# A change to a kernel

A Trainium2 kernel in Tile. Each change is traced through the code before it is run; then its result is given, and at the end why.

## The inputs

From the reference program:

~~~python
kernel_name = 'mk_xattn_ffn_d2_seqx_r4_8e1316'
~~~

The reference program's inputs, by name, type and shape:

~~~text
x: float32 [16, 112, 256]
ctx_1024: float32 [16, 375, 256]
mask_1x1xSxS2_ff0: float32 [1, 1, 112, 375]
mask_BxS_bk1: bool [16, 112]
L0_xattn_wq: float32 [256, 256]
L0_xattn_wk: float32 [256, 256]
L0_xattn_wv: float32 [256, 256]
L0_xattn_wo: float32 [256, 256]
L0_ffn_wr: float32 [8, 256]
L0_ffn_w1: float32 [8, 256, 1024]
L0_ffn_b1: float32 [8, 1024]
L0_ffn_w2: float32 [8, 1024, 256]
L0_ffn_b2: float32 [8, 256]
L1_ffn_gate_w: float32 [256, 8]
L1_ffn_w1: float32 [8, 256, 1024]
L1_ffn_w2: float32 [8, 1024, 256]
L1_ffn_w3: float32 [8, 256, 1024]
~~~

## The kernel

This version passes the check below. Parts that the changes do not touch are left out, as marked.

~~~python
from contextlib import ExitStack
import concourse.bass as bass
import concourse.tile as tile
from concourse import mybir
from concourse.masks import make_identity
from concourse._compat import with_exitstack
F32 = mybir.dt.float32
I32 = mybir.dt.int32
U32 = mybir.dt.uint32
U8 = mybir.dt.uint8
AF = mybir.ActivationFunctionType
ALU = mybir.AluOpType
AX = mybir.AxisListType
PSUM = bass.MemoryType.PSUM
DRAM = bass.MemoryType.DRAM
B, S, S2, D = 16, 112, 375, 256
H, HD = 16, 16
E, F = 8, 1024
KC = D // 128
FC = F // 128
NK, KT = 3, 125
T = B * S
TOP_K = 2
CAP = max(8, int(max(1, T * TOP_K // E) * 1.25))
NJ = CAP // S
ROWS = E * CAP
FULL = T
# ... lines 28 to 34 stand in the diff
JITTER2 = 0.02
assert CAP == NJ * S and S2 == NK * KT and CAP1 == 5 * ST and (FULL - CAP1) % (3 * ST) == 0
@with_exitstack
def xattn_ffn_kernel(ctx: ExitStack, tc: tile.TileContext, a: dict, out: bass.AP):
    nc = tc.nc
    const = ctx.enter_context(tc.tile_pool(name="const", bufs=1))
    dram = ctx.enter_context(tc.tile_pool(name="dram", bufs=1, space=DRAM))
    wpool = ctx.enter_context(tc.tile_pool(name="wpool", bufs=2))
    small = ctx.enter_context(tc.tile_pool(name="small", bufs=2))
    ident = const.tile([128, 128], F32, name="ident")
    make_identity(nc, ident)
    ones = const.tile([S, S], F32, name="ones")
    nc.gpsimd.memset(ones, 1.0)
    before = const.tile([S, S], F32, name="before")
    nc.gpsimd.affine_select(
        out=before, in_=ones, pattern=[[1, S]], compare_op=ALU.is_gt, fill=0.0, base=0, channel_multiplier=-1
    )
    iota8 = const.tile([S, E], F32, name="iota8")
# ... lines 53 to 66 stand in the diff
    bias1 = const.tile([S, B], F32, name="bias1")
    wrT = const.tile([128, KC, E], F32, name="wrT")
    gw = const.tile([128, KC, E], F32, name="gw")
    b1T = const.tile([128, E, FC], F32, name="b1T")
    mults = const.tile([S, B, TOP_K], F32, name="mults")
    dest1 = const.tile([S, B, TOP_K], I32, name="dest1")
    macc1 = const.tile([S, B + 1, E], F32, name="macc1")
    nc.gpsimd.memset(macc1[:, 0, :], 0.0)
    most = const.tile([1, 1], I32, name="most")
    def w_in(src, e, name, pool=wpool):
        t = pool.tile([128, KC, F], F32, tag="w", name=f"{name}_{e}")
        nc.sync.dma_start(out=t, in_=src[e].rearrange("(k p) f -> p k f", p=128))
        return t
    def w_out(src, e, name, pool=wpool):
# ... lines 81 to 86 stand in the diff
        nc.vector.bn_aggr(out=mv[:, j, :], in_=st)
# ... lines 88 to 94 stand in the diff
        for _ in range(3):
            nc.gpsimd.tensor_tensor(t, r, r, ALU.mult)
            nc.gpsimd.tensor_tensor(t, t, v, ALU.mult)
            nc.gpsimd.tensor_scalar(t, t, -0.5, 1.5, ALU.mult, ALU.add)
# ... lines 99 to 106 stand in the diff
        for k in range(KC):
# ... lines 108 to 121 stand in the diff
            iota8.unsqueeze(1).unsqueeze(1).to_broadcast(full),
            num.unsqueeze(3).to_broadcast(full),
            ALU.is_equal,
# ... lines 125 to 131 stand in the diff
        return m
    def places(psum, tag, acc, t0, oh, m, n):
# ... lines 134 to 142 stand in the diff
    def scatter(name, slots, rows, src):
        inst = nc.gpsimd.indirect_dma_start(
            out=slots[:, :], out_offset=bass.IndirectOffsetOnAxis(ap=rows, axis=0), in_=src, in_offset=None
        ).ins
        if scattered[name]:
            tc.declare_no_dep(inst, group=name, reason="other rows")
# ... lines 149 to 159 stand in the diff
    c_T = [cpool.tile([128, KC, S2], F32, name=f"cT_{b}") for b in range(B)]
    with tc.tile_pool(name="aw", bufs=1) as aw, tc.tile_pool(name="ap", bufs=2) as ap, tc.tile_pool(
        name="ps_sc", bufs=4, space=PSUM
    ) as ps_sc, tc.tile_pool(name="ps_t", bufs=3, space=PSUM) as ps_t, tc.tile_pool(
        name="ps_av", bufs=1, space=PSUM
    ) as ps_av:
        wq = aw.tile([128, KC, D], F32, name="wq")
        wk = aw.tile([128, KC, D], F32, name="wk")
        wv = aw.tile([128, KC, D], F32, name="wv")
        wo = aw.tile([128, KC, D], F32, name="wo")
# ... lines 170 to 176 stand in the diff
            nc.sync.dma_start(out=c_nat[b], in_=a["ctx_1024"][b].rearrange("(c p) d -> p c d", p=KT))
        def load_x(b0, n):
            nc.sync.dma_start(out=x[:, b0 : b0 + n, :], in_=a["x"][b0 : b0 + n].rearrange("b s d -> s b d"))
        def load_w(q, t, n):
            q.dma_start(out=t, in_=a[f"L0_xattn_{n}"].rearrange("(k p) f -> p k f", p=128))
        load_c(0)
        load_w(nc.scalar, wk, "wk")
        load_x(0, 2)
        load_w(nc.scalar, wq, "wq")
        load_w(nc.sync, wv, "wv")
        nc.sync.dma_start(out=nmask, in_=a["mask_1x1xSxS2_ff0"][0, 0])
# ... lines 188 to 197 left out
        load_c(3)
        nc.sync.dma_start(out=wr_nat, in_=a["L0_ffn_wr"])
        nc.sync.dma_start(out=gw, in_=a["L1_ffn_gate_w"].rearrange("(k p) e -> p k e", p=128))
        nc.sync.dma_start(out=b1_nat, in_=a["L0_ffn_b1"].rearrange("e (k p) -> (e k) p", p=128))
        load_c(4)
        nc.sync.dma_start(out=mrow, in_=a["mask_BxS_bk1"])
        load_c(5)
        load_x(8, 4)
        for b in range(6, B):
            load_c(b)
# ... lines 208 to 223 stand in the diff
        band = ap.tile([128, 2, 4, HD], F32, tag="raw", name="band", bufs=1)
        nc.vector.tensor_copy(band, ident.rearrange("q (i p d) -> q p i d", i=4, p=2))
# ... lines 226 to 232 stand in the diff
            return ps_t.tile([128, 512], F32, tag="t", name=name)
        def context_T(b):
            for k in range(KC):
                ps = bank("ps_c")
                for c in range(NK):
                    nc.tensor.transpose(
                        ps[:, c * KT : (c + 1) * KT], c_nat[b][:, c, k * 128 : (k + 1) * 128], ident[:KT, :KT]
                    )
                if k:
                    nc.vector.tensor_copy(c_T[b][:, k, :], ps[:, :S2])
                else:
                    nc.scalar.copy(c_T[b][:, k, :], ps[:, :S2])
        def key_T(b, c):
            if c == 0:
                kTs[b] = ap.tile([128, KC, S2], F32, tag="kT", name="kT")
            ps = bank("ps_k")
            for k in range(KC):
                nc.tensor.matmul(
                    ps[:, :S2], wk[:, k, c * 128 : (c + 1) * 128], c_T[b][:, k, :], start=(k == 0), stop=(k == KC - 1)
                )
            nc.scalar.copy(kTs[b][:, c, :], ps[:, :S2])
# ... lines 254 to 268 left out
        def layer_norm1(g):
            mv = small.tile([S, QB, 2], F32, tag="mv1", name="mv1")
# ... lines 271 to 273 left out
        def normed1(g):
            mv, rstd = xn1[g]
# ... lines 276 to 285 left out
        def query_T(g):
            xnT = qTs[g]
            qT = qTs[g] = ap.tile([128, 2, KC, QB * S], F32, tag="qT", name="qT")
# ... lines 289 to 296 left out
            nc.scalar.activation(qT[:, 0], src, AF.Copy, scale=par[:, 0:1])
            nc.vector.tensor_scalar(qT[:, 1], src, par[:, 1:2], None, ALU.mult)
        def queries_first(b):
            raw = raws.pop(b)
            ps = bank("ps_r")
            for n in range(NG):
                nc.tensor.transpose(ps[:S, n * 128 : (n + 1) * 128], raw[:, n, :], ident)
            src = ps[:S, :].rearrange("s (n i w) -> s n i w", n=NG, i=4)
            rs = small.tile([S, NG, 4, 1], F32, tag="rs", name="rs")
            nc.vector.reciprocal(rs, src[:, :, :, HD : HD + 1])
            o = ap.tile([S, NG, 4, HD], F32, tag="o", name="o", bufs=1)
            nc.vector.tensor_tensor(o, src[:, :, :, 0:HD], rs.to_broadcast([S, NG, 4, HD]), ALU.mult)
            raws[b] = o
        def heads_first(b):
            o = raws.pop(b).rearrange("s n i d -> s (n i d)")
            oTs[b] = ap.tile([128, KC, S], F32, tag="oT", name="oT", bufs=1)
            ps = bank("ps_u")
            for k in range(KC):
                nc.tensor.transpose(ps[:, k * S : (k + 1) * S], o[:, k * 128 : (k + 1) * 128], ident[:S, :S])
            nc.scalar.copy(oTs[b], ps[:, : KC * S].rearrange("p (k s) -> p k s", k=KC))
        def output(b):
            oT = oTs.pop(b)
            ps = bank("ps_o")
# ... lines 320 to 325 stand in the diff
        def normed2(b):
            mv, rstd = xn2[b]
            xn2[b] = normed(ap, mv, rstd, 0, x[:, b, :], "xn2", 6)
        def routing_T(b):
            xTs[b] = ap.tile([128, KC, S], F32, tag="xT", name="xT", bufs=1)
            ps = bank("ps_xT")
            for k in range(KC):
                nc.tensor.transpose(ps[:, k * S : (k + 1) * S], xn2[b][:, k * 128 : (k + 1) * 128], ident[:S, :S])
            nc.scalar.copy(xTs[b], ps[:, : KC * S].rearrange("p (k s) -> p k s", k=KC))
        def logits(b):
# ... lines 336 to 342 stand in the diff
                nc.tensor.matmul(ps[:S, :E], xT[:, k, :], wrT[:, k, :], start=(k == 0), stop=(k == KC - 1))
            nc.vector.tensor_copy(lgs[g][:, b - t0, :], ps[:S, :E])
# ... lines 345 to 371 stand in the diff
            qT, kT = qTs[b // QB], kTs[b]
            q0 = (b % QB) * S
            ps = []
            for i in range(4):
                r = slice(32 * i, 32 * i + 32)
                t = ps_sc.tile([S, S2], F32, tag="sc", name="ps_s")
                nc.tensor.matmul(t, qT[r, p, c, q0 : q0 + S], kT[r, c, :], start=True, stop=True)
                ps.append(t)
            return ps, small.tile([S, 4], F32, tag="nmx", name="nmx"), []
        def least(got, i):
            ps, nmx, ss = got
            s = ap.tile([S, S2], F32, tag="s", name="s", bufs=8)
            nc.vector.tensor_tensor_reduce(
                out=s, in0=ps[i], in1=nmask, scale=1.0, scalar=BIG, op0=ALU.add, op1=ALU.min,
                accum_out=nmx[:, i : i + 1],
            )
            ss.append(s)
        def exps(got, i):
            nc.scalar.activation(got[2][i], got[2][i], AF.Exp, bias=got[1][:, i : i + 1], scale=-1.0)
        def turn(k, got, c):
            pt = bank("ps_at")
            for i, s in enumerate(got[2]):
                nc.tensor.transpose(pt[:KT, i * S : (i + 1) * S], s[:, c * KT : (c + 1) * KT], ident[:S, :S])
            aT = ap.tile([KT, 4, S], F32, tag="aT", name="aT", bufs=4)
            src = pt[:KT, : 4 * S].rearrange("k (i s) -> k i s", i=4)
            if c == 1:
                nc.vector.tensor_copy(aT, src)
            else:
                nc.scalar.copy(aT, src)
            turned[k, c] = aT
        def weigh(k, c):
            b, n = divmod(k, NG)
            aT = turned.pop((k, c))
            if b not in avs:
                avs[b] = ps_av.tile([128, NG, S], F32, tag="av", name="av")
            for i in range(4):
                h = 8 * (n // 2) + 2 * i + n % 2
                nc.tensor.matmul(
                    avs[b][32 * i : 32 * i + 32, n, :],
                    vs[b % 2][:, c, h, :],
                    aT[:, i, :],
                    start=(c == 0),
                    stop=(c == NK - 1),
                )
            if n == NG - 1 and c == NK - 1:
                raws[b] = ap.tile([128, NG, S], F32, tag="raw", name="raw", bufs=1)
                nc.scalar.copy(raws[b], avs.pop(b))
        def small_T():
            mrow_f = ap.tile([B, S], F32, tag="raw", name="mrow_f", bufs=1)
# ... lines 421 to 427 stand in the diff
            nc.vector.tensor_copy(wrT, psr[:, : KC * E].rearrange("p (k e) -> p k e", e=E))
            psb = bank("psb")
            nc.tensor.transpose(psb[:, : E * FC], b1_nat, ident[: E * FC, : E * FC])
            nc.vector.tensor_copy(b1T, psb[:, : E * FC].rearrange("p (e k) -> p e k", k=FC))
        STEPS = NG * B
        beside = {}
        def put(step, place, f, *args):
            beside.setdefault((step, place), []).append((f, args))
        for b in range(B):
            if b:
                at = NG * (b - 1)
                put(at, 0, context_T, b)
                put(at + 1, 0, key_T, b, 0)
                put(at + 1, 2, value, b, 2, 1)
                put(at + 2, 0, key_T, b, 1)
                if b % QB == 0:
                    put(at - 3, 2, layer_norm1, b // QB)
                    put(at - 1, 0, normed1, b // QB)
                    put(at, 2, query_n, b // QB)
                    put(at + 3, 0, query_T, b // QB)
                put(at + 3, 1, value, b, 0, 2)
            at = NG * b
# ... lines 450 to 455 left out
        for g, (t0, n) in enumerate(GROUPS):
            at = NG * (t0 + n - 1) + 12
# ... lines 458 to 460 left out
        engines = {mybir.EngineType.PE, mybir.EngineType.Activation, mybir.EngineType.DVE}
        with tc.manual_schedule(engines=engines):
# ... lines 463 to 473 left out
            for step in range(max(at for at, _ in beside) + 1):
# ... lines 475 to 487 left out
                if now:
                    exps(got, 1)
                    least(got, 2)
                    least(got, 3)
                back = 2 <= step < STEPS + 2
                if back:
                    weigh(step - 2, 0)
                    weigh(step - 2, 1)
                if was:
                    turn(step - 1, was, 1)
                if now:
                    exps(got, 2)
                place(1)
                if now:
                    exps(got, 3)
                if back:
                    weigh(step - 2, 2)
                if was:
                    turn(step - 1, was, 2)
                place(2)
    HALVES = ((0, 3), (3, 2))
    with tc.tile_pool(name="fp", bufs=2) as fp, tc.tile_pool(name="fw", bufs=2) as fw, tc.tile_pool(name="ps_ft", bufs=2, space=PSUM) as ps_ft, tc.tile_pool(
# ... lines 510 to 516 stand in the diff
            after_scatters("xg", load)
# ... lines 518 to 523 stand in the diff
            for f in range(FC):
                ps = ps_fh.tile([128, 3 * S], F32, tag="h", name="ps_h")
                for k in range(KC):
                    nc.tensor.matmul(
                        ps[:, : nj * S],
                        w1[:, k, f * 128 : (f + 1) * 128],
                        xsT[:, k, j0 * S : (j0 + nj) * S],
                        start=(k == 0),
                        stop=(k == KC - 1),
                    )
                nc.scalar.activation(
# ... lines 535 to 551 stand in the diff
            (xs, b2), w1, w2 = nxt, w1_next, w2_next
            if e + 1 < E:
                nxt = load_slots(e + 1)
# ... lines 555 to 673 stand in the diff
    ) as vpool, tc.tile_pool(name="gw", bufs=2) as gwp, tc.tile_pool(name="ps_gh", bufs=2, space=PSUM) as ps_gh, tc.tile_pool(
        name="ps_gy", bufs=2, space=PSUM
    ) as ps_gy, tc.tile_pool(name="ps_gt", bufs=2, space=PSUM) as ps_gt:
        MAXT = 3
        def slots1(e, r0, nt):
            xs = gp.tile([ST, CAP1 // ST, D], F32, tag="xs", name="xs")
            row = e * FULL + r0
            load = nc.sync.dma_start(
                out=xs[:, :nt, :], in_=xg1[row : row + nt * ST, :].rearrange("(j p) d -> p j d", p=ST)
            )
            after_scatters("xg1", load)
            xT = gp.tile([128, KC, CAP1], F32, tag="xT", name="xT")
            for j in range(nt):
                ps = ps_gt.tile([128, KC, ST], F32, tag="t", name="ps_t")
                for k in range(KC):
                    nc.tensor.transpose(ps[:, k, :], xs[:, j, k * 128 : (k + 1) * 128], ident)
                nc.vector.tensor_copy(xT[:, :, j * ST : (j + 1) * ST], ps)
            return xT
        def hidden1(w1, w3, xT, j0, nt):
            n = nt * ST
            hT = gp.tile([128, FC, MAXT * ST], F32, tag="hT", name="hT")
            for f in range(FC):
# ... lines 696 to 726 left out
        pending = None
        xT = slots1(0, 0, CAP1 // ST)
        for e in range(E):
            w1, w3, w2 = weights1(e)
            xT_next = None
            for j0, nt in ((0, 3), (3, 2)):
                hT = hidden1(w1, w3, xT, j0, nt)
# ... lines 734 to 737 left out
                pending = (hT, w2, e * FULL + j0 * ST, nt)
            xT = xT_next
        result1(*pending)
        n_most = nc.values_load(most[0:1, 0:1], min_val=0, max_val=T)
        with tc.If(n_most > CAP1):
            for e in range(E):
                w1, w3, w2 = weights1(e)
                for r0 in range(CAP1, FULL, MAXT * ST):
                    hT = hidden1(w1, w3, slots1(e, r0, MAXT), 0, MAXT)
                    result1(hT, w2, e * FULL + r0, MAXT)
        for t in range(B):
            for k in range(TOP_K):
                yt = gp.tile([S, D], F32, tag="yt", name="yt", bufs=8)
                nc.gpsimd.indirect_dma_start(
                    out=yt,
                    out_offset=None,
                    in_=yg1[:, :],
                    in_offset=bass.IndirectOffsetOnAxis(ap=dest1[:, t, k : k + 1], axis=0),
# ... lines 756 to 781 left out
~~~

## The check

Each version is built for the chip and then run in the instruction-level simulator with its race detector on. The run must end, and the outputs must be finite and agree with the reference within bounds. A version can fail by a data race, a semaphore race, a deadlock, NaN or inf, wrong values, a read of memory that it has not written, or a refusal by the build. The simulator fills memory that was never written with NaN and refuses most reads of bytes that still belong to an earlier tile. Tile gives a tile its slot at its first write; tiles of one tag take their slots in the order in which the code first writes them, while other ready work may be reordered; a deadlock over slots is found when the kernel is built.

## Change 1, to the kernel above

~~~diff
--- before.py
+++ after.py
@@ -28,7 +28,8 @@
 CAP1 = 640
 ST = 128
 NG = 4
-G = 4
+GROUPS = ((0, 4), (4, 4), (8, 4), (12, 2), (14, 1), (15, 1))
+W = D + 4
 EPS = 1e-5
 NEG_BIG = 1.0e9
 BIG = 3.0e38
@@ -53,14 +54,18 @@
     nc.gpsimd.iota(iota8, pattern=[[1, E]], base=0, channel_multiplier=0, allow_small_or_imprecise_dtypes=True)
     spare = const.tile([S, 1], F32, name="spare")
     nc.gpsimd.iota(spare, pattern=[[0, 1]], base=ROWS, channel_multiplier=1, allow_small_or_imprecise_dtypes=True)
-    zeros = const.tile([128, D], F32, name="zeros")
-    nc.gpsimd.memset(zeros, 0.0)
-    xg = dram.tile([ROWS + S, D], F32, name="xg")
-    yg = dram.tile([ROWS + S, D], F32, name="yg")
+    blank = const.tile([128, W], F32, name="blank")
+    nc.gpsimd.memset(blank, 0.0)
+    nc.gpsimd.iota(
+        blank[:, W - 1 : W], pattern=[[0, 1]], base=T, channel_multiplier=1, allow_small_or_imprecise_dtypes=True
+    )
+    numbers = const.tile([S, B], F32, name="numbers")
+    nc.gpsimd.iota(numbers, pattern=[[S, B]], base=0, channel_multiplier=1, allow_small_or_imprecise_dtypes=True)
+    xg = dram.tile([ROWS + S, W], F32, name="xg")
+    xd = dram.tile([T + 128, D], F32, name="xd")
     xg1 = dram.tile([E * FULL, D], F32, name="xg1")
     yg1 = dram.tile([E * FULL, D], F32, name="yg1")
     x = const.tile([S, B, D], F32, name="x")
-    gates = const.tile([S, B, TOP_K], F32, name="gates")
     dest = const.tile([S, B, TOP_K], I32, name="dest")
     macc = const.tile([S, B + 1, E], F32, name="macc")
     nc.gpsimd.memset(macc[:, 0, :], 0.0)
@@ -81,6 +86,8 @@
         t = pool.tile([128, FC, D], F32, tag="w", name=f"{name}_{e}")
         nc.sync.dma_start(out=t, in_=src[e].rearrange("(k p) d -> p k d", p=128))
         return t
+    def of_group(n, shape, name, dtype=F32):
+        return small.tile([S, 4, *shape], dtype, tag=name, name=name, bufs=3)[:, :n]
     def stats(mv, j, xt):
         st = small.tile([S, 6], F32, tag="st", name="st")
         nc.vector.bn_stats(out=st, in_=xt)
@@ -88,7 +95,7 @@
     def rstd_of(mv, n):
         v = small.tile([S, n], F32, tag=f"var{n}", name="var")
         nc.vector.tensor_scalar(v, mv[:, :, 1], EPS, None, ALU.add)
-        r = small.tile([S, n], F32, tag=f"rstd{n}", name="rstd")
+        r = small.tile([S, n], F32, tag=f"rstd{n}", name="rstd", bufs=4)
         nc.vector.tensor_scalar(r.bitcast(I32), v.bitcast(I32), 1, None, ALU.arith_shift_right)
         nc.vector.tensor_scalar(r.bitcast(I32), r.bitcast(I32), -1.0, float(0x5F3759DF), ALU.mult, ALU.add)
         t = small.tile([S, n], F32, tag=f"newton{n}", name="newton")
@@ -99,8 +106,8 @@
             nc.gpsimd.tensor_tensor(r, r, t, ALU.mult)
         return r
     def normed(pool, mv, rstd, j, xt, tag, bufs=2):
-        xn = pool.tile([S, D], F32, tag=tag, name=tag, bufs=bufs)
-        nc.vector.tensor_scalar(xn, xt, mv[:, j, 0:1], rstd[:, j : j + 1], ALU.subtract, ALU.mult)
+        xn = pool.tile([S, W], F32, tag=tag, name=tag, bufs=bufs)
+        nc.vector.tensor_scalar(xn[:, :D], xt, mv[:, j, 0:1], rstd[:, j : j + 1], ALU.subtract, ALU.mult)
         return xn
     def transposed(psum, tag, dst, src):
         ps = psum.tile([128, KC, S], F32, tag=tag, name="ps_t")
@@ -108,14 +115,14 @@
             nc.tensor.transpose(ps[:, k, :], src[:, k * 128 : (k + 1) * 128], ident[:S, :S])
         nc.scalar.copy(dst, ps)
     def top2(lg, n):
-        srt = small.tile([S, n, 8], F32, tag=f"srt{n}", name="srt")
-        ind = small.tile([S, n, 8], U32, tag=f"ind{n}", name="ind")
+        srt = of_group(n, [8], "srt")
+        ind = of_group(n, [8], "ind", U32)
         for j in range(n):
             nc.vector.max(srt[:, j, :], lg[:, j, :])
             nc.vector.max_index(ind[:, j, :], srt[:, j, :], lg[:, j, :])
-        num = small.tile([S, n, TOP_K], F32, tag=f"num{n}", name="num")
+        num = of_group(n, [TOP_K], "num")
         nc.vector.tensor_copy(num, ind[:, :, 0:TOP_K])
-        oh = small.tile([S, n, TOP_K, E], F32, tag=f"oh{n}", name="oh")
+        oh = of_group(n, [TOP_K, E], "oh")
         full = [S, n, TOP_K, E]
         nc.vector.tensor_tensor(
             oh,
@@ -125,7 +132,7 @@
         )
         return srt, num, oh
     def choices(acc, t0, oh, n):
-        m = small.tile([S, n, E], F32, tag=f"m{n}", name="m")
+        m = of_group(n, [E], "m")
         nc.vector.tensor_tensor(m, oh[:, :, 0, :], oh[:, :, 1, :], ALU.add)
         for j in range(n):
             nc.vector.tensor_tensor(acc[:, t0 + j + 1, :], acc[:, t0 + j, :], m[:, j, :], ALU.add)
@@ -134,9 +141,9 @@
         psp = psum.tile([S, n, E], F32, tag=tag, name="ps_p")
         nc.tensor.matmul(psp, before, m, start=True, stop=False)
         nc.tensor.matmul(psp, ones, acc[:, t0 : t0 + n, :], start=False, stop=True)
-        pr = small.tile([S, n, TOP_K, E], F32, tag=f"pr{n}", name="pr")
+        pr = of_group(n, [TOP_K, E], "pr")
         nc.vector.tensor_tensor(pr, oh, psp.unsqueeze(2).to_broadcast([S, n, TOP_K, E]), ALU.mult)
-        pos = small.tile([S, n, TOP_K], F32, tag=f"pos{n}", name="pos")
+        pos = of_group(n, [TOP_K], "pos")
         nc.vector.tensor_reduce(pos, pr, AX.X, ALU.add)
         return pos
     scattered = {"xg": [], "xg1": []}
@@ -149,11 +156,24 @@
         tc.add_to_no_dep_group(name, inst)
         scattered[name].append(inst)
     def after_scatters(name, load):
-        for inst in scattered[name]:
+        wait_for(load.ins, scattered[name])
+    def wait_for(inst, others):
+        for other in others:
             tc.add_manual_dep(
-                load.ins, inst.name,
-                mybir.DependencyInfo(mybir.DependencyClass.Sync, mybir.DependencyReason.DATA), reason="slots",
+                inst, other.name,
+                mybir.DependencyInfo(mybir.DependencyClass.Sync, mybir.DependencyReason.DATA), reason="order",
             )
+    def add_to_tokens(name, e, total, token, y, added):
+        inst = nc.gpsimd.indirect_dma_start(
+            out=total[:, :], out_offset=bass.IndirectOffsetOnAxis(ap=token, axis=0), in_=y, in_offset=None,
+            compute_op=ALU.add,
+        ).ins
+        group = f"{name}{e}"
+        if added[-1]:
+            tc.declare_no_dep(inst, group=group, reason="other rows")
+        tc.add_to_no_dep_group(group, inst)
+        wait_for(inst, added[-2])
+        added[-1].append(inst)
     cstack = ExitStack()
     cpool = cstack.enter_context(tc.tile_pool(name="cpool", bufs=1))
     c_nat = [cpool.tile([KT, NK, D], F32, name=f"c_{b}") for b in range(B)]
@@ -170,7 +190,7 @@
         nmask = aw.tile([S, S2], F32, name="nmask")
         mrow = aw.tile([B, S], U8, name="mrow")
         wr_nat = ap.tile([E, D], F32, tag="xn2", name="wr_nat", bufs=6)
-        b1_nat = aw.tile([E * FC, 128], F32, name="b1_nat")
+        b1_nat = ap.tile([E * FC, 128], F32, tag="xT", name="b1_nat", bufs=1)
         vs = [aw.tile([KT, NK, H, 2 * HD], F32, name=f"v_{i}") for i in range(2)]
         par = aw.tile([128, 2], F32, name="par")
         def load_c(b):
@@ -208,16 +228,16 @@
             if b == 9:
                 load_x(12, 4)
         nc.sync.dma_start(
-            out=xg[0:ROWS, :].rearrange("(p r) d -> p r d", p=128),
-            in_=zeros.unsqueeze(1).to_broadcast([128, ROWS // 128, D]),
+            out=xg[0:ROWS, :].rearrange("(r p) d -> p r d", p=128),
+            in_=blank.unsqueeze(1).to_broadcast([128, ROWS // 128, W]),
         )
-        nc.sync.dma_start(out=yg[ROWS : ROWS + S, :], in_=zeros[:S, :])
+        based = [nc.sync.dma_start(out=xd[T : T + 128, :], in_=blank[:, :D]).ins]
         w1_next, w2_next = w_in(a["L0_ffn_w1"], 0, "w1"), w_out(a["L0_ffn_w2"], 0, "w2")
         for slots in (xg1, yg1):
             for e in range(E):
                 nc.sync.dma_start(
                     out=slots[e * FULL : (e + 1) * FULL, :].rearrange("(p r) d -> p r d", p=128),
-                    in_=zeros.unsqueeze(1).to_broadcast([128, FULL // 128, D]),
+                    in_=blank[:, :D].unsqueeze(1).to_broadcast([128, FULL // 128, D]),
                 )
         for v in vs:
             nc.gpsimd.memset(v, 1.0)
@@ -226,7 +246,6 @@
         nc.vector.tensor_reduce(par, band.rearrange("q p i d -> q p (i d)"), AX.X, ALU.add)
         nc.vector.tensor_scalar(par, par, -1.0 / HD**0.5, None, ALU.mult)
         QB = 2
-        GROUPS = ((0, 4), (4, 4), (8, 4), (12, 2), (14, 1), (15, 1))
         group_of = {b: g for g, (t0, n) in enumerate(GROUPS) for b in range(t0, t0 + n)}
         qTs, kTs, avs, raws, oTs, xTs, xn1, xn2, lgs, routed, turned = ({} for _ in range(11))
         def bank(name):
@@ -320,6 +339,7 @@
             for k in range(KC):
                 nc.tensor.matmul(ps[:S, :D], oT[:, k, :], wo[:, k, :], start=(k == 0), stop=(k == KC - 1))
             nc.vector.tensor_tensor(x[:, b, :], ps[:S, :D], x[:, b, :], ALU.add)
+            based.append(nc.sync.dma_start(out=xd[b * S : (b + 1) * S, :], in_=x[:, b, :]).ins)
             mv = small.tile([S, 1, 2], F32, tag="mv2", name="mv2")
             stats(mv, 0, x[:, b, :])
             xn2[b] = mv, rstd_of(mv, 1)
@@ -336,7 +356,7 @@
             g = group_of[b]
             t0, n = GROUPS[g]
             if b == t0:
-                lgs[g] = small.tile([S, n, E], F32, tag=f"lg{n}", name="lg")
+                lgs[g] = of_group(n, [E], "lg")
             xT = xTs.pop(b)
             ps = bank("ps_l")
             for k in range(KC):
@@ -345,27 +365,34 @@
         def route_a(g):
             t0, n = GROUPS[g]
             srt, num, oh = top2(lgs.pop(g), n)
-            routed[g] = srt, num, oh, choices(macc, t0, oh, n)
+            e2 = of_group(n, [], "e2")
+            nc.vector.tensor_tensor(e2, srt[:, :, 1], srt[:, :, 0], ALU.subtract)
+            nc.scalar.activation(e2, e2, AF.Exp)
+            m = choices(macc, t0, oh, n)
+            info = of_group(n, [W - D], "info")
+            den = of_group(n, [], "den")
+            nc.vector.tensor_scalar(den, e2, 1.0, None, ALU.add)
+            nc.vector.reciprocal(den, den)
+            nc.vector.tensor_tensor(info[:, :, 0], e2, den, ALU.mult)
+            nc.vector.tensor_tensor(info[:, :, 1], den, info[:, :, 0], ALU.subtract)
+            nc.vector.tensor_copy(info[:, :, 2], num[:, :, 0])
+            nc.vector.tensor_copy(info[:, :, 3], numbers[:, t0 : t0 + n])
+            for j in range(n):
+                nc.scalar.copy(xn2[t0 + j][:, D:W], info[:, j, :])
+            routed[g] = num, oh, m
         def route_b(g):
             t0, n = GROUPS[g]
-            srt, num, oh, m = routed.pop(g)
+            num, oh, m = routed.pop(g)
             pos = places(ps_t, "t", macc, t0, oh, m, n)
-            keep = small.tile([S, n, TOP_K], F32, tag=f"keep{n}", name="keep")
+            keep = of_group(n, [TOP_K], "keep")
             nc.vector.tensor_scalar(keep, pos, float(CAP), None, ALU.is_lt)
-            row = small.tile([S, n, TOP_K], F32, tag=f"row{n}", name="row")
+            row = of_group(n, [TOP_K], "row")
             nc.vector.scalar_tensor_tensor(row, num, float(CAP), pos, ALU.mult, ALU.add)
             nc.vector.scalar_tensor_tensor(row, row, spare, keep, ALU.subtract, ALU.mult)
             nc.vector.tensor_scalar(dest[:, t0 : t0 + n, :], row, spare, None, ALU.add)
             for j in range(n):
                 for k in range(TOP_K):
                     scatter("xg", xg, dest[:, t0 + j, k : k + 1], xn2[t0 + j])
-            e2 = small.tile([S, n], F32, tag=f"e2{n}", name="e2")
-            nc.vector.tensor_tensor(e2, srt[:, :, 1], srt[:, :, 0], ALU.subtract)
-            nc.scalar.activation(e2, e2, AF.Exp)
-            den = small.tile([S, n], F32, tag=f"den{n}", name="den")
-            nc.vector.tensor_scalar(den, e2, 1.0, None, ALU.add)
-            nc.vector.reciprocal(gates[:, t0 : t0 + n, 0], den)
-            nc.vector.tensor_tensor(gates[:, t0 : t0 + n, 1], e2, gates[:, t0 : t0 + n, 0], ALU.mult)
         def scores(k):
             b, n = divmod(k, NG)
             c, p = n // 2, n % 2
@@ -421,7 +448,7 @@
             nc.vector.tensor_copy(mrow_f, mrow)
             psm = bank("psm")
             nc.tensor.transpose(psm[:S, :B], mrow_f, ident[:B, :B])
-            nc.vector.tensor_scalar(bias1, psm[:S, :B], NEG_BIG, -NEG_BIG, ALU.mult, ALU.add)
+            nc.vector.tensor_scalar(bias1, psm[:S, :B], -NEG_BIG, NEG_BIG, ALU.mult, ALU.add)
             psr = bank("psr")
             for k in range(KC):
                 nc.tensor.transpose(psr[:, k * E : (k + 1) * E], wr_nat[:, k * 128 : (k + 1) * 128], ident[:E, :E])
@@ -510,7 +537,7 @@
         name="ps_fh", bufs=3, space=PSUM
     ) as ps_fh, tc.tile_pool(name="ps_fy", bufs=2, space=PSUM) as ps_fy:
         def load_slots(e):
-            t = fp.tile([S, NJ, D], F32, tag="xs", name="xs")
+            t = fp.tile([S, NJ, W], F32, tag="xs", name="xs")
             load = nc.sync.dma_start(
                 out=t, in_=xg[e * CAP : (e + 1) * CAP, :].rearrange("(j p) d -> p j d", p=S)
             )
@@ -518,6 +545,13 @@
             b2 = fp.tile([S, D], F32, tag="b2", name="b2")
             nc.sync.dma_start(out=b2, in_=a["L0_ffn_b2"][e : e + 1, :].to_broadcast([S, D]))
             return t, b2
+        def weights_of(xs, e):
+            gate = fp.tile([S, NJ], F32, tag="gate", name="gate", bufs=3)
+            nc.vector.scalar_tensor_tensor(gate, xs[:, :, D + 2], float(e), xs[:, :, D + 1], ALU.is_equal, ALU.mult)
+            nc.vector.tensor_tensor(gate, gate, xs[:, :, D], ALU.add)
+            token = fp.tile([S, NJ], I32, tag="token", name="token", bufs=3)
+            nc.vector.tensor_copy(token, xs[:, :, D + 3])
+            return gate, token
         def hidden0(xsT, w1, e, half):
             j0, nj = HALVES[half]
             hT = fp.tile([128, FC, 3 * S], F32, tag="hT", name="hT")
@@ -535,17 +569,21 @@
                     hT[:, f, : nj * S], ps[:, : nj * S], AF.Gelu_apprx_tanh, bias=b1T[:, e, f : f + 1]
                 )
             return hT
-        def result0(hT, w2, b2, y, half):
+        added = [based]
+        def result0(e, hT, w2, b2, half, gate, token):
             j0, nj = HALVES[half]
+            if half == 0:
+                added.append([])
             for j in range(nj):
                 ps = ps_fy.tile([S, D], F32, tag="y", name="ps_y")
                 for f in range(FC):
                     nc.tensor.matmul(
                         ps, hT[:, f, j * S : (j + 1) * S], w2[:, f, :], start=(f == 0), stop=(f == FC - 1)
                     )
-                nc.vector.tensor_tensor(y[:, j0 + j, :], ps, b2, ALU.add)
-        def store0(e, y):
-            nc.sync.dma_start(out=yg[e * CAP : (e + 1) * CAP, :].rearrange("(j p) d -> p j d", p=S), in_=y)
+                y = fp.tile([S, D], F32, tag="y", name="y", bufs=4)
+                nc.vector.tensor_tensor(y, ps, b2, ALU.add)
+                nc.vector.tensor_scalar(y, y, gate[:, j0 + j : j0 + j + 1], None, ALU.mult)
+                add_to_tokens("xd", e, xd, token[:, j0 + j : j0 + j + 1], y, added)
         nxt = load_slots(0)
         pending = None
         for e in range(E):
@@ -555,119 +593,187 @@
                 pool = wpool if e % 2 else fw
                 w1_next = w_in(a["L0_ffn_w1"], e + 1, "w1", pool)
                 w2_next = w_out(a["L0_ffn_w2"], e + 1, "w2", pool)
+            gate, token = weights_of(xs, e)
             xsT = fp.tile([128, KC, CAP], F32, tag="xsT", name="xsT")
             for j in range(NJ):
                 ps = ps_ft.tile([128, KC, S], F32, tag="t", name="ps_t")
                 for k in range(KC):
                     nc.tensor.transpose(ps[:, k, :], xs[:, j, k * 128 : (k + 1) * 128], ident[:S, :S])
                 nc.vector.tensor_copy(xsT[:, :, j * S : (j + 1) * S], ps)
-            y = fp.tile([S, NJ, D], F32, tag="y", name="y")
             for half in range(2):
                 hT = hidden0(xsT, w1, e, half)
                 if pending is not None:
-                    result0(*pending[0])
-                    if pending[1] is not None:
-                        store0(*pending[1])
-                pending = ((hT, w2, b2, y, half), (e, y) if half else None)
-        result0(*pending[0])
-        store0(*pending[1])
+                    result0(*pending)
+                pending = (e, hT, w2, b2, half, gate, token)
+        result0(*pending)
     with tc.tile_pool(name="bp", bufs=2) as bp, tc.tile_pool(name="ps_bs", bufs=2, space=PSUM) as ps_bs, tc.tile_pool(
         name="ps_bt", bufs=3, space=PSUM
     ) as ps_bt, tc.tile_pool(name="ps_bo", bufs=2, space=PSUM) as ps_bo, tc.tile_pool(
         name="ps_bl", bufs=1, space=PSUM
     ) as ps_bl:
-        def combine(t):
-            for k in range(TOP_K):
-                yt = bp.tile([S, D], F32, tag="yt", name="yt", bufs=6)
-                nc.gpsimd.indirect_dma_start(
-                    out=yt,
-                    out_offset=None,
-                    in_=yg[:, :],
-                    in_offset=bass.IndirectOffsetOnAxis(ap=dest[:, t, k : k + 1], axis=0),
-                )
-                nc.vector.scalar_tensor_tensor(
-                    x[:, t, :], yt, gates[:, t, k : k + 1], x[:, t, :], ALU.mult, ALU.add
-                )
-        def route1(g):
-            rstd = rstd_of(mv4s[g], G)
-            psl = ps_bl.tile([S, G, E], F32, tag="l", name="ps_l")
-            xns = []
-            for j in range(G):
-                b = g * G + j
-                xn = normed(bp, mv4s[g], rstd, j, x[:, b, :], "xn2", 6)
-                xns.append(xn)
-                xT = bp.tile([128, KC, S], F32, tag="xT", name="xT")
-                transposed(ps_bt, "t", xT, xn)
-                for k in range(KC):
-                    nc.tensor.matmul(
-                        psl[:, j, :], xT[:, k, :], gw[:, k, :], start=(k == 0), stop=(k == KC - 1)
-                    )
-            lg = small.tile([S, G, E], F32, tag="lg", name="lg")
-            nc.vector.tensor_copy(lg, psl)
-            srt, num, oh = top2(lg, G)
-            full = [S, G, TOP_K, E]
+        LOADS = ((0, 1), (1, 3), (4, 4), (8, 4), (12, 4))
+        for t0, n in LOADS:
+            load = nc.sync.dma_start(
+                out=x[:, t0 : t0 + n, :], in_=xd[t0 * S : (t0 + n) * S, :].rearrange("(b s) d -> s b d", s=S)
+            )
+            wait_for(load.ins, added[-1])
+        norm3, xn3, qTs, ss, aTs, pos_ = {}, {}, {}, {}, {}, {}
+        mv4s, norm4, xn4, xT4, lgs, routed = {}, {}, {}, {}, {}, {}
+        group_of = {b: g for g, (t0, n) in enumerate(GROUPS) for b in range(t0, t0 + n)}
+        def layer_norm3(i):
+            t0, n = LOADS[i]
+            mv = bp.tile([S, n, 2], F32, tag=f"mv3{n}", name="mv3")
+            for j in range(n):
+                stats(mv, j, x[:, t0 + j, :])
+            rstd = rstd_of(mv, n)
+            for j in range(n):
+                norm3[t0 + j] = mv, rstd, j
+        def normed3(b):
+            xn3[b] = normed(bp, *norm3.pop(b), x[:, b, :], "xn3", 3)
+        def query(b):
+            xn = xn3.pop(b)
+            ps = ps_bt.tile([128, 512], F32, tag="t", name="ps_q")
+            for k in range(KC):
+                nc.tensor.transpose(ps[:, k * S : (k + 1) * S], xn[:, k * 128 : (k + 1) * 128], ident[:S, :S])
+            qTs[b] = bp.tile([128, KC, S], F32, tag="qT", name="qT")
+            nc.scalar.activation(
+                qTs[b], ps[:, : KC * S].rearrange("p (k s) -> p k s", k=KC), AF.Copy, scale=-1.0 / D**0.5
+            )
+        def scores(b):
+            qT = qTs.pop(b)
+            ps = ps_bs.tile([S, S2], F32, tag="s", name="ps_s")
+            for k in range(KC):
+                nc.tensor.matmul(ps, qT[:, k, :], c_T[b][:, k, :], start=(k == 0), stop=(k == KC - 1))
+            s = bp.tile([S, S2], F32, tag="s", name="s", bufs=3)
+            nm = small.tile([S, 1], F32, tag="nm", name="nm", bufs=3)
+            nc.vector.tensor_tensor_reduce(
+                out=s, in0=ps, in1=bias1[:, b : b + 1].to_broadcast([S, S2]), scale=1.0, scalar=BIG,
+                op0=ALU.add, op1=ALU.min, accum_out=nm,
+            )
+            ss[b] = s, nm, small.tile([S, 1], F32, tag="sm", name="sm", bufs=4)
+        def exps(b):
+            s, nm, sm = ss[b]
+            nc.scalar.activation(s, s, AF.Exp, bias=nm, scale=-1.0, accum_out=sm)
+        def turn(b):
+            s, _, sm = ss.pop(b)
+            ps = ps_bt.tile([128, 512], F32, tag="t", name="ps_at")
+            for c in range(NK):
+                nc.tensor.transpose(ps[:KT, c * S : (c + 1) * S], s[:, c * KT : (c + 1) * KT], ident[:S, :S])
+            aT = bp.tile([KT, NK, S], F32, tag="aT", name="aT", bufs=3)
+            nc.scalar.copy(aT, ps[:KT, : NK * S].rearrange("k (c s) -> k c s", c=NK))
+            aTs[b] = aT, sm
+        def weigh(b):
+            aT, sm = aTs.pop(b)
+            po = ps_bo.tile([S, D], F32, tag="o", name="ps_o")
+            for c in range(NK):
+                nc.tensor.matmul(po, aT[:, c, :], c_nat[b][:, c, :], start=(c == 0), stop=(c == NK - 1))
+            pos_[b] = po, sm
+        def finish(b):
+            po, sm = pos_.pop(b)
+            rs = small.tile([S, 1], F32, tag="rs", name="rs")
+            nc.vector.reciprocal(rs, sm)
+            nc.vector.scalar_tensor_tensor(x[:, b, :], po, rs, x[:, b, :], ALU.mult, ALU.add)
+            g = group_of[b]
+            t0, n = GROUPS[g]
+            if b == t0:
+                mv4s[g] = bp.tile([S, n, 2], F32, tag=f"mv4{n}", name="mv4")
+            stats(mv4s[g], b - t0, x[:, b, :])
+            if b == t0 + n - 1:
+                norm4[g] = rstd_of(mv4s[g], n)
+        def normed4(b):
+            g = group_of[b]
+            xn4[b] = normed(bp, mv4s[g], norm4[g], b - GROUPS[g][0], x[:, b, :], "xn4", 9)
+        def routing_T(b):
+            ps = ps_bt.tile([128, 512], F32, tag="t", name="ps_xT")
+            for k in range(KC):
+                nc.tensor.transpose(ps[:, k * S : (k + 1) * S], xn4[b][:, k * 128 : (k + 1) * 128], ident[:S, :S])
+            xT4[b] = bp.tile([128, KC, S], F32, tag="xT", name="xT", bufs=3)
+            nc.scalar.copy(xT4[b], ps[:, : KC * S].rearrange("p (k s) -> p k s", k=KC))
+        def logits(b):
+            g = group_of[b]
+            t0, n = GROUPS[g]
+            if b == t0:
+                lgs[g] = of_group(n, [E], "lg")
+            xT = xT4.pop(b)
+            ps = ps_bl.tile([S, 4 * E], F32, tag="l", name="ps_l")
+            for k in range(KC):
+                nc.tensor.matmul(ps[:, :E], xT[:, k, :], gw[:, k, :], start=(k == 0), stop=(k == KC - 1))
+            nc.scalar.copy(lgs[g][:, b - t0, :], ps[:, :E])
+        def route_a(g):
+            t0, n = GROUPS[g]
+            lg = lgs.pop(g)
+            srt, num, oh = top2(lg, n)
+            routed[g] = lg, srt, num, oh, choices(macc1, t0, oh, n)
+        def route_b(g):
+            t0, n = GROUPS[g]
+            lg, srt, num, oh, m = routed[g]
+            pos = places(ps_bl, "l", macc1, t0, oh, m, n)
+            nc.vector.scalar_tensor_tensor(dest1[:, t0 : t0 + n, :], num, float(FULL), pos, ALU.mult, ALU.add)
+            for j in range(n):
+                for k in range(TOP_K):
+                    scatter("xg1", xg1, dest1[:, t0 + j, k : k + 1], xn4[t0 + j][:, :D])
+        def route_c(g):
+            t0, n = GROUPS[g]
+            lg, srt, num, oh, m = routed.pop(g)
+            full = [S, n, TOP_K, E]
             thr = srt[:, :, 0:TOP_K].unsqueeze(3).to_broadcast(full)
-            ab = small.tile([S, G, E], F32, tag="ab", name="ab")
+            ab = of_group(n, [E], "ab")
             nc.vector.scalar_tensor_tensor(ab, lg, -1.0, lg, ALU.mult, ALU.max)
-            f = small.tile(full, F32, tag="f", name="f")
+            f = of_group(n, [TOP_K, E], "f")
             nc.vector.tensor_tensor(f, ab.unsqueeze(2).to_broadcast(full), thr, ALU.max)
-            d = small.tile(full, F32, tag="d", name="d")
+            d = of_group(n, [TOP_K, E], "d")
             nc.vector.tensor_tensor(d, thr, lg.unsqueeze(2).to_broadcast(full), ALU.subtract)
-            keep = small.tile(full, F32, tag="keep1", name="keep")
+            keep = of_group(n, [TOP_K, E], "keep1")
             nc.vector.scalar_tensor_tensor(keep, f, JITTER2, d, ALU.mult, ALU.is_ge)
             nc.vector.tensor_tensor(keep[:, :, 1, :], keep[:, :, 1, :], oh[:, :, 0, :], ALU.is_gt)
             nc.vector.tensor_scalar(d, d, 0.0, None, ALU.max)
             nc.scalar.activation(d, d, AF.Exp, scale=-1.0)
             nc.vector.tensor_tensor(d, d, keep, ALU.mult)
-            t0 = g * G
-            mult = mults[:, t0 : t0 + G, :]
+            mult = mults[:, t0 : t0 + n, :]
             nc.vector.tensor_reduce(mult, d, AX.X, ALU.add)
             nc.vector.reciprocal(mult, mult)
-            pos = places(ps_bl, "l", macc1, t0, oh, choices(macc1, t0, oh, G), G)
-            nc.vector.scalar_tensor_tensor(dest1[:, t0 : t0 + G, :], num, float(FULL), pos, ALU.mult, ALU.add)
-            for j in range(G):
-                for k in range(TOP_K):
-                    scatter("xg1", xg1, dest1[:, t0 + j, k : k + 1], xns[j])
-        def attend(b, qT):
-            ps = ps_bs.tile([S, S2], F32, tag="s", name="ps_s")
-            for k in range(KC):
-                nc.tensor.matmul(ps, qT[:, k, :], c_T[b][:, k, :], start=(k == 0), stop=(k == KC - 1))
-            s = bp.tile([S, S2], F32, tag="s", name="s", bufs=3)
-            nc.vector.tensor_scalar(s, ps, 1.0 / D**0.5, bias1[:, b : b + 1], ALU.mult, ALU.add)
-            nm = small.tile([S, 1], F32, tag="nm", name="nm")
-            nc.vector.tensor_reduce(nm, s, AX.X, ALU.max, negate=True)
-            sm = small.tile([S, 1], F32, tag="sm", name="sm")
-            nc.scalar.activation(s, s, AF.Exp, bias=nm, accum_out=sm)
-            rs = small.tile([S, 1], F32, tag="rs", name="rs")
-            nc.vector.reciprocal(rs, sm)
-            pt = ps_bt.tile([KT, NK, S], F32, tag="t", name="ps_at")
-            for c in range(NK):
-                nc.tensor.transpose(pt[:, c, :], s[:, c * KT : (c + 1) * KT], ident[:S, :S])
-            aT = bp.tile([KT, NK, S], F32, tag="aT", name="aT")
-            nc.vector.tensor_copy(aT, pt)
-            po = ps_bo.tile([S, D], F32, tag="o", name="ps_o")
-            for c in range(NK):
-                nc.tensor.matmul(po, aT[:, c, :], c_nat[b][:, c, :], start=(c == 0), stop=(c == NK - 1))
-            nc.vector.scalar_tensor_tensor(x[:, b, :], po, rs, x[:, b, :], ALU.mult, ALU.add)
-        mv4s = {}
-        for g in range(B // G):
-            mv4s[g] = bp.tile([S, G, 2], F32, tag="mv4", name="mv4")
-            mv3 = small.tile([S, G, 2], F32, tag="mv", name="mv3")
-            for j in range(G):
-                combine(g * G + j)
-                stats(mv3, j, x[:, g * G + j, :])
-            rstd = rstd_of(mv3, G)
-            for j in range(G):
-                b = g * G + j
-                xn = normed(bp, mv3, rstd, j, x[:, b, :], "xn")
-                qT = bp.tile([128, KC, S], F32, tag="qT", name="qT")
-                transposed(ps_bt, "t", qT, xn)
-                attend(b, qT)
-                stats(mv4s[g], j, x[:, b, :])
-            route1(g)
-        pst = ps_bl.tile([S, G, E], F32, tag="l", name="ps_n")
-        nc.tensor.matmul(pst[:, 0, :], ones, macc1[:, B, :], start=True, stop=True)
-        nc.vector.tensor_reduce(most, pst[0:1, 0, :], AX.X, ALU.max)
+        beside = {}
+        def put(step, f, *args):
+            beside.setdefault(step, []).append((f, args))
+        for i, (t0, n) in enumerate(LOADS):
+            if t0 >= 4:
+                put(t0 - 4, layer_norm3, i)
+        for g, (t0, n) in enumerate(GROUPS):
+            at = t0 + n - 1 + (4 if n > 2 else 3)
+            for j in range(n):
+                put(at + j // 2, normed4, t0 + j)
+                put(at + 1 + j // 2, routing_T, t0 + j)
+                put(at + 2 + j // 2, logits, t0 + j)
+            at += 2 + (n - 1) // 2
+            put(at + 1, route_a, g)
+            put(at + 2, route_b, g)
+            put(at + 3, route_c, g)
+        engines = {mybir.EngineType.PE, mybir.EngineType.Activation, mybir.EngineType.DVE}
+        with tc.manual_schedule(engines=engines):
+            layer_norm3(0)
+            layer_norm3(1)
+            normed3(0)
+            query(0)
+            for step in range(max(beside) + 1):
+                if step < B:
+                    scores(step)
+                if step + 1 < B:
+                    normed3(step + 1)
+                if 1 <= step <= B:
+                    turn(step - 1)
+                if 2 <= step < B + 2:
+                    weigh(step - 2)
+                if step + 1 < B:
+                    query(step + 1)
+                if step < B:
+                    exps(step)
+                if 2 <= step < B + 2:
+                    finish(step - 2)
+                for f, args in beside.get(step, ()):
+                    f(*args)
+            pst = ps_bl.tile([S, 4 * E], F32, tag="l", name="ps_n")
+            nc.tensor.matmul(pst[:, :E], ones, macc1[:, B, :], start=True, stop=True)
+            nc.vector.tensor_reduce(most, pst[0:1, :E], AX.X, ALU.max)
     cstack.close()
     with tc.tile_pool(name="gp", bufs=2) as gp, tc.tile_pool(
         name="vpool", bufs=2
~~~

### Trace

1. Hunks in order.
- `GROUPS` moves up, `G` goes, `W = D + 4 = 260`.
- `zeros` becomes `blank` [128, 260], last column an iota from T = 1792; new `numbers`; `xg` widens to W; `xd` [1920, 256] replaces `yg`; `gates` goes.
- `of_group`: [S, 4, ...] tiles, bufs=3, one tag per name.
- `rstd{n}` bufs=4; `normed` tiles widen to W.
- `top2`, `choices`, `places` use `of_group`.
- New `wait_for`, `add_to_tokens` (accumulating indirect DMA).
- `b1_nat` moves to tag "xT" of `ap`, bufs=1.
- `xg` fill uses `(r p)`; `xd` spare rows zeroed; `xg1`/`yg1` from `blank[:, :D]`.
- `output` stores x[:, b] to `xd`.
- `route_a` writes `info` into `xn2[:, D:W]`; gate code leaves `route_b`.
- `bias1` changes sign.
- Layer-0 FFN: `xs` widens, `weights_of`, per-tile `y`, adds into `xd`.
- Second attention: reloads x from `xd`, pipelined under `manual_schedule`.

2. Does `b1_nat` on tag "xT" block a slot? It is first written by the early `dma_start(out=b1_nat...)` and last read in `small_T` by `transpose(psb..., b1_nat...)`. `routing_T(0)` writes the next "xT" tile. The call of `small_T` is left out. `logits` needs `wrT` from `small_T`, and `mrow_f` there holds tag "raw" (bufs=1), whose next writer is `weigh` of batch 0, which `routing_T(0)` depends on. So `small_T` precedes it. Slot size becomes max(512, 896) bytes. No cycle forms.

3. SBUF growth. `xn2`: 6 × 16 bytes plus padding; most `of_group` tags replace three or four per-n tags at bufs 2; `b1_nat` frees 512 bytes. The total cannot be formed from the printed lines. In `bp`, `xn4` takes 9 × 1040 bytes plus padding, with `aw` and `ap` already closed.

4. Are all W columns written before a scatter? `scatter("xg", ..., xn2[t0 + j])` reads 260 columns: 0..255 from `normed`, 256..259 from `nc.scalar.copy(xn2[t0 + j][:, D:W], info[:, j, :])` in `route_a`, which fills `routed[g]` for `route_b`. `info` columns 0..3 are each written. `xn3`, `xn4` are read only in columns below 256 (`xn4[...][:, :D]`). The `xn1` readers are left out. `xn2` lifetime still ends at the scatter.

5. Gates. den = 1/(1+e2) = g0; info0 = g1; info1 = g0 − g1; info2 = first expert. `gate = (xs[D+2] == e) * xs[D+1] + xs[D]` gives g0 for the first choice, g1 otherwise. Empty slots hold 0, 0, 0, so gate 0 even for e = 0. Token number is s + 112·b, matching `xd[b * S : (b + 1) * S]`. Dropped tokens go to rows ≥ ROWS = 4480, never loaded, so they add nothing, as the zero rows of `yg` did.

6. Are indices unique within one accumulating DMA? The Trainium skill, DMA: Bandwidth & Descriptors, states that repeated indices lose addends and that concurrent accumulates on the same bytes lose writes. CAP = 560, NJ = 5. One DMA covers 112 consecutive `xg` rows. Empty row ρ carries token 1792 + ρ mod 128 through `(r p)`; 112 consecutive rows give distinct values, maximum 1919, inside `xd`. Real tokens appear once per expert. Uniqueness holds per DMA.

7. Do two DMAs of one expert hit the same `xd` row? Expert 0: tile j=3 covers rows 336..447, j=4 rows 448..559. Row 336 mod 128 = 80 and row 464 mod 128 = 80: both map to `xd` row 1872 when both are empty. Total load is 3584 choices over 8 experts, mean 448; an expert with at most 431 tokens has rows r and r+128 both empty (431 and 559), in different tiles. Some expert under 432 is likely but depends on data. These DMAs are in group `f"{name}{e}"` with `tc.declare_no_dep(..., reason="other rows")`, and `wait_for(inst, added[-2])` reaches only the previous expert, or `based` for expert 0. On the chip the addend is y × 0 into a row never read, so values are unharmed. Whether the detector flags this overlap or honours the declaration, the Trainium skill does not say. The existing `xg` scatters overlap similarly on spare rows only when tokens drop, which is also data dependent, so they settle nothing. This stays open as a possible race.

8. Cross-expert order. `added = [based]`; `result0` with half 0 appends a list. Call order: (e0,h0), (e0,h1), (e1,h0), ... so `added[-1]` is always expert e and `added[-2]` is e−1, or `based` (17 DMAs) for e = 0. The final loads run `wait_for(load.ins, added[-1])` on expert 7's five DMAs, each chained to earlier experts by Sync waits. Real rows are ordered. `y` has bufs=4 and is released by its DMA; `gate`/`token` bufs=3 hold two live experts.

9. Sign of second attention. qT is scaled by −1/16, so ps = −score. Old bias: m·1e9 − 1e9; new: −m·1e9 + 1e9, its negation. s = −(score + bias), nm = min s, exp(−s + nm) is the softmax numerator. For masked rows, adding 1e9 rounds to multiples of 64 with symmetric rounding, equal to the old form. `in1` is a step-0 SBUF broadcast beside one PSUM input, within the one-PSUM-input rule.

10. Manual schedule slots. `mv34`: LOADS 2, 3, 4 at steps 0, 4, 8, bufs=2. Tile i=2 is last read by `normed3(7)` at step 6, before step 8. `norm3[4]` exists at step 0, needed at step 3. `rstd4`: writes at steps 0, 4, 5 (`finish(3)`), 8, 9, 13; the fifth reuses the first, free at step 6; the sixth reuses the third, last read by `normed4(3)` at step 8. `mv44`: g0 written step 2, read to step 8; g2 written at step 10. `mv41`: two tiles. `sm`: written step b, read step b+2, bufs=4. `s`, `aT`, `po`, `qT` live at most two steps. All fit.

11. Routing steps. g0: at = 7, `normed4` 7, 7, 8, 8; `logits` 9, 9, 10, 10; routes 11, 12, 13. g1 routes 15..17, g2 `normed4` 15, 16, routes 19..21. g3: at = 16, `norm4` from step 15, routes 19..21. g4: at = 17, routes 20..22. g5: at = 18, routes 21..23. Within a step, groups run in index order, so `macc1` is built g2 then g3 at step 19.

12. `xn4`, bufs=9. Write order: step 15: 8, 9; step 16: 10, 11, 12, 13; 17: 14; 18: 15. Tiles 0..3 free after step 12, 4..7 after step 16's `route_b(1)`, which is put before g2's entries. At step 15 six are live; at step 18 eight (8..15). Under nine.

13. `of_group` tags, bufs=3. `lg`: g2 written 17, g3 18, g4 19, g5 20; g2 is last read by `route_c(2)` at step 21 on DVE (`lg` in `ab`, `d`). g1's tile is free after step 17. At step 20 `logits(15)` needs a fourth slot while g2, g3, g4 are live until steps 21, 21, 22.

14. Does that wait resolve? `nc.scalar.copy(lgs[5]...)` sits on ACT at step 20 and waits for `route_c(2)`'s DVE reads. DVE order before them: step 20 `route_b(2)`, `route_b(3)`, `route_a(4)`, then step 21 `route_c(2)`. `ps_bl` has one bank: `places(2)`, `places(3)` precede `logits(15)`, so those need no stalled copy. `route_c(2)` reads `lg` last in `d = thr − lg`, before its ACT Exp. `lg` g2 is released with DVE alone, so the copy proceeds. The PE order holds too.

15. `srt`, `oh`, `num`, `m`. `route_a`: g2, g3 at 19, g4 at 20, g5 at 21. At step 21 the order is `route_c(2)`, `route_c(3)`, `route_b(4)`, `route_a(5)`; g2's `srt` and `oh` are read before g5 writes. `route_c(2)`'s `d * keep` waits on the Exp, behind the copy freed in step 14. `route_b(4)`'s `psp` follows that copy. No cycle.

16. Weighing. Slots, values and real-row order close. The riskiest new access is the accumulate into `xd`: real rows are closed by `wait_for(inst, added[-2])`, spare rows only by `declare_no_dep`. A race report there is possible, and the fourth `lg` tile under fixed engine order could be refused by the build; neither is certain. The forecast is a pass.

Verdict before the run: it passes the check (chance of passing: 57 in 100).

### Result

The version failed with a data race.

~~~text
RaceCondition: Single-core race (core 0)
READ(xd_85) without proper synchronization with prior op WRITE(xd_85) that updates DMASW0_49 to 96, but this READ only waited on DMASW0_49 >= 80. Both are SDMA packets (numbered per (queue, engine) ring, over the whole run, in the order their producers registered them): prior is packet #40 on SWDGE queue 0 (qPoolDynamic) engine 10; current is packet #41 on SWDGE queue 0 (qPoolDynamic) engine 13: different SDMA engines of one queue, and nothing but a waited semaphore orders packets across engines. Remedy: wait the earlier DMA's semaphore before issuing the later one, or keep every packet of one [cut]
Prior Instruction I-6174 :  PL DMACopy wait:S[DVE_49]>=805 out=[dt.float32@xd_85_set:[[256, 1920], [1, 256]]] in=[dt.float32@y_6169_set:[[256, 112], [1, 256]], dt.int32@token_5929_set+3:[[5, 112], [1, 1]], R[Pool_last_index_6172]] queue=qPoolDynamic mode=Copy oob_is_err=True cce_op=AluOpType.add single_packet=False ant_dge_precooked=False  update:S[DMASW0_49]+=16
Current Instruction I-6189 :  PL DMACopy wait:S[DVE_49]>=807 out=[dt.float32@xd_85_set:[[256, 1920], [1, 256]]] in=[dt.float32@y_6184_set:[[256, 112], [1, 256]], dt.int32@token_5929_set+4:[[5, 112], [1, 1]], R[Pool_last_index_6187]] queue=qPoolDynamic mode=Copy oob_is_err=True cce_op=AluOpType.add single_packet=False ant_dge_precooked=False  update:S[DMASW1_49]+=16
~~~

## Trying a fix

Step 7 found this. Prior I-6174 reads column `token_5929_set+3`, current I-6189 column `+4`: tiles j=3 and j=4 of one expert. I-6189 waits only for `DMASW0_49 >= 80`, not the 96 of I-6174. `wait_for(inst, added[-2])` covers other experts only, so spare numbers must differ over all CAP rows.

~~~diff
--- before.py
+++ after.py
@@ -55,13 +55,13 @@
     spare = const.tile([S, 1], F32, name="spare")
     nc.gpsimd.iota(spare, pattern=[[0, 1]], base=ROWS, channel_multiplier=1, allow_small_or_imprecise_dtypes=True)
-    blank = const.tile([128, W], F32, name="blank")
+    blank = const.tile([128, D], F32, name="blank")
     nc.gpsimd.memset(blank, 0.0)
-    nc.gpsimd.iota(
-        blank[:, W - 1 : W], pattern=[[0, 1]], base=T, channel_multiplier=1, allow_small_or_imprecise_dtypes=True
-    )
-    numbers = const.tile([S, B], F32, name="numbers")
-    nc.gpsimd.iota(numbers, pattern=[[S, B]], base=0, channel_multiplier=1, allow_small_or_imprecise_dtypes=True)
+    numbers = const.tile([S, B + NJ], F32, name="numbers")
+    nc.gpsimd.iota(numbers, pattern=[[S, B + NJ]], base=0, channel_multiplier=1, allow_small_or_imprecise_dtypes=True)
+    tail = const.tile([S, NJ, W - D], F32, name="tail")
+    nc.gpsimd.memset(tail, 0.0)
+    nc.vector.tensor_copy(tail[:, :, W - D - 1], numbers[:, B : B + NJ])
     xg = dram.tile([ROWS + S, W], F32, name="xg")
-    xd = dram.tile([T + 128, D], F32, name="xd")
+    xd = dram.tile([T + CAP, D], F32, name="xd")
     xg1 = dram.tile([E * FULL, D], F32, name="xg1")
     yg1 = dram.tile([E * FULL, D], F32, name="yg1")
@@ -229,8 +229,15 @@
                 load_x(12, 4)
         nc.sync.dma_start(
-            out=xg[0:ROWS, :].rearrange("(r p) d -> p r d", p=128),
-            in_=blank.unsqueeze(1).to_broadcast([128, ROWS // 128, W]),
+            out=xg[0:ROWS, :D].rearrange("(r p) d -> p r d", p=128),
+            in_=blank.unsqueeze(1).to_broadcast([128, ROWS // 128, D]),
         )
-        based = [nc.sync.dma_start(out=xd[T : T + 128, :], in_=blank[:, :D]).ins]
+        for e in range(E):
+            nc.sync.dma_start(out=xg[e * CAP : (e + 1) * CAP, D:W].rearrange("(j p) d -> p j d", p=S), in_=tail)
+        based = [
+            nc.sync.dma_start(
+                out=xd[T : T + CAP, :].rearrange("(j p) d -> p j d", p=S),
+                in_=blank[:S, :].unsqueeze(1).to_broadcast([S, NJ, D]),
+            ).ins
+        ]
         w1_next, w2_next = w_in(a["L0_ffn_w1"], 0, "w1"), w_out(a["L0_ffn_w2"], 0, "w2")
         for slots in (xg1, yg1):
~~~

Slot 112·j + p of every expert now carries 1792 + 112·j + p, so its 560 numbers are distinct and end at 2351, the last row of `xd`. Equal numbers in successive experts stay ordered by `added[-2]`. The build already passed, so slots close; `tail` and the wider `numbers` add about 100 bytes per partition. Eight short fills are new writers of `xg` ahead of the scatters. The second attention may still hide a fault. Chance of passing: 80 in 100.

The patched version passed the check.

The run confirms that distinct spare rows close the race, and that the eight fills and the second attention pass; the version was not run on a chip. The patch removes the shared rows and takes back no part of the change. "spare numbers must differ" is too strong: a wait between one expert's DMAs would also do. "other experts only" misses expert 0, whose `added[-2]` is `based`.

## Why change 1 failed

The rule stands in the Trainium skill, DMA: Bandwidth & Descriptors: an accumulate reads its destination and writes it later, and another accumulate's or plain DMA's write that lands in between is lost. The remedy is to wait for the earlier DMA's semaphore. Before the change, `store0` wrote plain rows of `yg`, disjoint between experts, so no two stores met.

On a chip an addend could be lost, but it is y × 0 into rows the reload never reads (not run); outputs look unharmed.

On a chip. Only the checker objects to this; by the code and the pages no harm to the result on a chip follows (not run).

The trace in hindsight. Step 7 found the pair ("Row 336 mod 128 = 80 and row 464 mod 128 = 80") and left it as "a possible race". It treated `declare_no_dep` as something the detector might honour. The printed check runs the race detector on the built kernel, and the declaration only removes a wait; no line of change 1 replaces that wait inside an expert.

Step 7's bound of 431 tokens holds: 431 and 559 lie in tiles 3 and 4. It also rightly called an expert under 432 likely, but the forecast did not use that. With 3584 choices over 8 experts, avoiding the overlap needs every expert at 432 or more, against a mean of 448. Step 6 had already cited the rule against concurrent accumulates on the same bytes.

Step 16 went wrong in weighing: "spare rows only by `declare_no_dep`" names no closing line, yet it concluded "The forecast is a pass." Its second worry, the fourth `lg` tile, is unchanged in the patched version, which builds and passes.

To carry over. When a change puts indirect writing or accumulating DMAs in one group under `declare_no_dep`, check that the index sets are disjoint across all DMAs of the group, filler indices for empty slots included, or that a semaphore wait orders those that share a row. Two accumulates on a shared row with no semaphore wait or explicit drain between them are a race even when the addend is zero.
